# A change to a kernel

A Trainium2 kernel in raw Bass. Each change is traced through the code before it is run; then its result is given, and at the end why.

## The inputs

The reference program's inputs, by name, type and shape:

~~~text
x: float32 [32, 128, 128]
ctx_768: float32 [32, 128, 96]
L0_xattn_ln1_g: float32 [128]
L0_xattn_ln1_b: float32 [128]
L0_xattn_Wq1: float32 [128, 1024]
L0_xattn_Wk1: float32 [128, 1024]
L0_xattn_Wv1: float32 [128, 1024]
L0_xattn_Wo1: float32 [1024, 128]
L0_xattn_bo1: float32 [128]
L0_xattn_ln2_g: float32 [128]
L0_xattn_ln2_b: float32 [128]
L0_xattn_Wq2: float32 [128, 1024]
L0_xattn_Wk2: float32 [96, 1024]
L0_xattn_Wv2: float32 [96, 1024]
L0_xattn_Wo2: float32 [1024, 128]
L0_xattn_bo2: float32 [128]
L0_xattn_ln3_g: float32 [128]
L0_xattn_ln3_b: float32 [128]
L0_xattn_Wp: float32 [128, 1024]
L0_xattn_bp: float32 [1024]
L0_xattn_Wf2: float32 [512, 128]
L0_xattn_bf2: float32 [128]
L1_xattn_Wq: float32 [128, 128]
L1_xattn_bq: float32 [128]
L1_xattn_Wk: float32 [96, 128]
L1_xattn_bk: float32 [128]
L1_xattn_Wv: float32 [96, 128]
L1_xattn_bv: float32 [128]
L1_xattn_Wo: float32 [128, 128]
L1_xattn_bo: float32 [128]
L1_xattn_ln_g: float32 [128]
L1_xattn_ln_b: float32 [128]
L1_xattn_W1: float32 [128, 512]
L1_xattn_b1: float32 [512]
L1_xattn_W2: float32 [512, 128]
L1_xattn_b2: float32 [128]
L2_xattn_Wq: float32 [128, 1024]
L2_xattn_Wk: float32 [96, 1024]
L2_xattn_Wv: float32 [96, 1024]
L2_xattn_Wo: float32 [1024, 128]
L2_xattn_bo: float32 [128]
L2_xattn_gamma: float32 [128]
L2_xattn_beta: float32 [128]
L3_xattn_Wq: float32 [128, 128]
L3_xattn_Wk: float32 [128, 96]
L3_xattn_Wv: float32 [128, 96]
L3_xattn_Wo: float32 [128, 128]
L3_xattn_bo: float32 [128]
~~~

## The kernel

This version passes the check below. Parts that the changes do not touch are left out, as marked.

~~~python
from contextlib import ExitStack
from dataclasses import dataclass
import concourse.bass as bass
from concourse import mybir
FP32 = mybir.dt.float32
ALU = mybir.AluOpType
ACT = mybir.ActivationFunctionType
AX = mybir.AxisListType
BATCHES, TOKENS, DIM = 32, 128, 128
CTX = 96
HEADS = 16
WIDE = 64
NARROW = DIM // HEADS
INNER = HEADS * WIDE
EPS = 1e-5
FF_HIDDEN = 4 * DIM
# ... lines 17 to 22 stand in the diff
    def plus(self, k):
        return At(self.n + k, self.i)
    def times(self, per, k=0):
        if self.i is None:
            return per * self.n + k
        return self.i * per + (per * self.n + k)
    @property
    def index(self):
        return self.times(1)
class Ring:
    BANKS = 4
    def __init__(self, order, steps, batches, other_orders):
        self.batches = batches
        self.nth, self.fill, self.at_fill = {}, {}, []
        seen = {"act": 0, "dve": 0}
        self.per_step = dict.fromkeys(seen, 0)
        for _, _, engine in order:
            self.per_step[engine] += 1
        self.engine = {name: engine for name, _, engine in order}
        for step in steps:
            for name, lag, engine in other_orders.get(step, order):
                if 0 <= step + lag < batches:
                    seen[engine] += 1
                    self.nth[name, step + lag] = seen[engine]
                    self.fill[name, step + lag] = len(self.at_fill)
                    self.at_fill.append((engine, seen[engine]))
    def count(self, name, at):
        base = self.nth[name, at.n]
        return base if at.i is None else at.i * self.per_step[self.engine[name]] + base
    def bank(self, name, at):
        return self.fill[name, at.n] % self.BANKS
    def before(self, name, at):
        n = self.fill[name, at.n] - self.BANKS
        if n < 0:
            return None
        engine, base = self.at_fill[n]
        return engine, (base if at.i is None else at.i * self.per_step[engine] + base)
def pipeline(engine, step, first, last, steady_first, steady_last, before_loop=lambda: None):
    count = (steady_last - steady_first + 1) // 2 * 2
# ... lines 62 to 70 left out
def keep_clock(nc, to, ident, count):
    for _ in range(count):
        nc.tensor.matmul(to, ident[:, :], ident[:, :], start=True, stop=True)
def build(nc, a, out):
    ctx = ExitStack()
    with ctx:
        def sb(name, shape):
            return ctx.enter_context(nc.sbuf_tensor(name, shape, FP32))
        def sem(name):
            return ctx.enter_context(nc.semaphore(name))
        x = sb("x", [TOKENS, BATCHES, DIM])
        ctxT = sb("ctxT", [CTX + 1, BATCHES, TOKENS])
        ident = sb("ident", [128, 128])
        ones_row = CTX
        W = {}
# ... lines 86 to 94 left out
        bq = sb("bq", [128, 1])
        head_mask = sb("head_mask", [128, SLOT_HEADS])
        quad_mask = sb("quad_mask", [128, 4])
# ... lines 98 to 103 left out
        norm = {n: (sb(f"{n}_g", [DIM, 1]), sb(f"{n}_b", [DIM, 1])) for n in ("ln1", "ln2", "ln3", "L1_ln", "L2_ln")}
        bias = {n: sb(f"bias_{n}", [128, DIM]) for n in ("L0a", "L0b", "L0ff", "L1", "L1ff", "L2", "L3")}
        minus_half = sb("minus_half", [128, 1])
        eps = sb("eps", [128, 1])
# ... lines 108 to 114 left out
        loaded = {g: sem(f"loaded_{g}") for g in groups}
        stored = sem("stored")
        loads = dict.fromkeys(loaded, 0)
        def load(queue, group, dst, src):
            loads[group] += 16
            queue.dma_start(dst, src).then_inc(loaded[group], 16)
# ... lines 121 to 133 left out
        with nc.Block() as block:
            @block.sync
            def _(sp):
                load(sp, "x_early", x[:, 0:early, :], x_dram[:, 0:early, :])
                load_norm(sp, "ln1", "ln1", "L0_xattn_ln1_g", "L0_xattn_ln1_b")
                for w in ("q", "k"):
                    load(sp, "L0a_qk", W["L0a", w][:, :], a[f"L0_xattn_W{w}1"])
            @block.gpsimd
            def _(pool):
                nc.gpsimd.memset(ident[:, :], 0.0).then_inc(consts_ready, 1)
                pool.wait_ge(consts_ready, 1)
                nc.gpsimd.affine_select(out=ident[:, :], in_=ident[:, :], compare_op=ALU.not_equal, fill=1.0,
                                        base=0, pattern=[[-1, 128]], channel_multiplier=1).then_inc(consts_ready, 1)
                nc.gpsimd.memset(minus_half[:, :], -0.5).then_inc(consts_ready, 1)
                nc.gpsimd.memset(eps[:, :], EPS).then_inc(consts_ready, 1)
                pool.wait_ge(consts_ready, 4)
        def later_loads(sp):
# ... lines 151 to 155 left out
            for w in ("q", "k", "v", "o"):
                src = a[f"L3_xattn_W{w}"]
# ... lines 158 to 182 left out
        with nc.sbuf_tensor("ctx_rows", [TOKENS, BATCHES, CTX], FP32) as ctx_rows:
            with nc.allow_non_contiguous_dma(reason="a few hundred bias elements, once"):
                attention(nc, "L0a", x, x, None, W["L0a", "q"], W["L0a", "k"], W["L0a", "v"], W["L0a", "o"],
                          ident, minus_half, eps, bias["L0a"], norm["ln1"], head=WIDE, kv_rows=DIM,
                          scale=WIDE ** -0.5, waits=[(loaded["x_early"], 16), (loaded["ln1"], 16 * 2)],
                          tensor_waits=[(loaded["L0a_qk"], 16 * 2)],
                          late_weights=(loaded["L0a"], L0A_LATE), late_x=(loaded["x"], X_LATE),
                          sync_program=later_loads)
            with ExitStack() as work:
                banks = work.enter_context(nc.psum_tensor("setup_banks", [128, 8, BANK], FP32))
                block = work.enter_context(nc.Block())
                @block.gpsimd
                def _(pool):
                    nc.gpsimd.memset(ctxT[ones_row:ones_row + 1, :, :], 1.0).then_inc(mask_ready, 1)
                    pool.wait_ge(mask_ready, 1)
                    nc.gpsimd.memset(head_mask[:, :], 1.0).then_inc(mask_ready, 1)
                    steps = 2
                    for lo in (0, 64):
                        for base, sign in ((0, 1), (NARROW - 1, -1)):
                            pool.wait_ge(mask_ready, steps)
                            part = head_mask[lo:lo + 64, :]
# ... lines 204 to 207 left out
                    pool.wait_ge(mask_ready, steps)
                    nc.gpsimd.tensor_tensor(quad_mask[:, :], head_mask[:, 0:4], head_mask[:, 4:8],
                                            ALU.add).then_inc(mask_ready, 1)
                    pool.wait_ge(mask_ready, steps + 1)
                @block.tensor
                def _(pe):
                    pe.wait_ge(loaded["ctx"], 16)
                    for n in range(BATCHES // 4):
                        if n >= 4:
                            pe.wait_ge(ctx_bank_copied["act" if n % 2 else "dve"], (n - 4) // 2 + 1)
                        for k in range(4):
                            last = nc.tensor.transpose(banks[0:CTX, 4 + n % 4, 128 * k:128 * k + 128],
                                                       ctx_rows[:, 4 * n + k, :], ident[:, :])
                        last.then_inc(ctx_bank_full, 1)
                    pe.wait_ge(loaded["L3"], 16 * 5)
                    for n, (w, cols) in enumerate((("q", DIM), ("k", CTX), ("v", CTX), ("o", DIM))):
                        nc.tensor.transpose(banks[0:cols, n, 0:DIM], W["L3", w][:, 0:cols],
                                            ident[:, :]).then_inc(w3_bank_full, 1)
                def copy_ctx(n):
                    return (ctxT[0:CTX, 4 * n:4 * n + 4, :],
                            banks[0:CTX, 4 + n % 4, :].rearrange("p (b t) -> p b t", b=4))
                @block.vector
                def _(dve):
                    for n in range(0, BATCHES // 4, 2):
                        dve.wait_ge(ctx_bank_full, n + 1)
                        nc.vector.tensor_copy(*copy_ctx(n)).then_inc(ctx_bank_copied["dve"], 1)
                    for n, (w, rows) in enumerate((("q", DIM), ("k", CTX), ("v", CTX), ("o", DIM))):
                        dve.wait_ge(w3_bank_full, n + 1)
                        nc.vector.tensor_copy(W["L3", w + "T"][0:rows, :], banks[0:rows, n, 0:DIM])
                @block.scalar
                def _(act):
                    for n in range(1, BATCHES // 4, 2):
                        act.wait_ge(ctx_bank_full, n + 1)
                        nc.scalar.activation(*copy_ctx(n), ACT.Copy).then_inc(ctx_bank_copied["act"], 1)
        attention(nc, "L0b", x, x, ctxT, W["L0b", "q"], W["L0b", "k"], W["L0b", "v"], W["L0b", "o"],
                  ident, minus_half, eps, bias["L0b"], norm["ln2"], head=WIDE, kv_rows=CTX, scale=WIDE ** -0.5,
                  waits=[(loaded["L0b"], loads["L0b"])])
# ... lines 245 to 253 stand in the diff
                     kv_rows=CTX, norm=norm["L2_ln"], out_scale=WIDE ** -0.5)
        narrow = Layer("L3", W["L3", "qT"], W["L3", "kT"], W["L3", "vT"], W["L3", "oT"], bias["L3"],
                       scale=NARROW ** -0.5, kv_rows=CTX)
        wide_and_narrow(nc, wide, narrow, x, ctxT, ident, minus_half, eps, quad_mask,
                        [(loaded["L2"], loads["L2"]), (loaded["L3"], loads["L3"])], (out_dram, stored))
def attention(nc, layer, x, dst, ctxT, wq, wk, wv, wo, ident, minus_half, eps, bias_o, norm, *, head, kv_rows,
              scale, waits, tensor_waits=None, q_bias=None, head_mask=None, out_scale=1.0, late_weights=None,
              late_x=None, sync_program=None, store=None):
    wide = head == WIDE
    residual = dst is x
    self_attention = ctxT is None
    if wide:
        order = [("q0", 2, "act"), ("k0", 2, "act"), ("Wo", -1, "dve"), ("T0", 0, "act"), ("T1", 0, "act"),
                 ("q1", 2, "act"), ("k1", 2, "act"), ("T2", 0, "act"), ("T3", 0, "act"),
                 ("v0", 1, "dve"), ("v1", 1, "dve"), ("hT", 3, "dve"), ("PV0", 0, "dve"), ("PV1", 0, "dve")]
    else:
        order = [("PV0", -1, "dve"), ("hT", 3, "dve"), ("qk", 2, "act"), ("T0", 0, "act"), ("T1", 0, "act"),
                 ("Wo", -1, "dve"), ("T2", 0, "act"), ("T3", 0, "act"), ("v0", 1, "act"), ("iT", 0, "act")]
    first, last = -4, BATCHES
    steady_first, steady_last = 3, BATCHES - 5
    if wide:
        other_orders = {}
    else:
        other_orders = {t: [order[2], order[1]] + order[3:] for t in (-1, 0)}
    ring = Ring(order, range(first, last + 1), BATCHES, other_orders)
    chunks = INNER // 128
    half_rows = 64
# ... lines 281 to 283 left out
    GROUP = 4
    QUAD = DIM // 4
    SKEW = QUAD + NARROW
    def here(at, lag):
        return 0 <= at.n + lag < BATCHES
    with ExitStack() as ctx:
        def sb(name, shape):
            return ctx.enter_context(nc.sbuf_tensor(f"{layer}_{name}", shape, FP32))
        def sem(name):
            return ctx.enter_context(nc.semaphore(f"{layer}_{name}"))
        rows_h = sb("rows_h", [TOKENS, DIM])
        hT = sb("hT", [DIM, 2, TOKENS])
        cT = None if self_attention else sb("cT", [kv_rows, 2, TOKENS])
        if wide:
            qT = sb("qT", [128, 2, chunks, TOKENS])
            kT = sb("kT", [128, 2, chunks, TOKENS])
            v = sb("v", [TOKENS, 2, INNER])
            oT = sb("oT", [128, chunks, TOKENS])
        else:
            qT = sb("qT", [128, 2, TOKENS])
            kT = sb("kT", [128, 2, TOKENS])
            k_apart = sb("k_apart", [128, 2, SLOT_HEADS, TOKENS])
            v = sb("v", [TOKENS, 2, 4, 4 * SKEW])
            oT = sb("oT", [128, 1, TOKENS])
            inv_wide = sb("inv_wide", [TOKENS, 2, HEADS, NARROW])
            invT = sb("invT", [128, TOKENS])
        probs = sb("probs", [TOKENS, PROBS_0 + PROBS_1, SLOT_HEADS, TOKENS])
        probsT = sb("probsT", [TOKENS, HEADS, TOKENS])
# ... lines 312 to 314 left out
        table_loader = sb("table_loader", [TOKENS, 1])
# ... lines 316 to 318 left out
        row_max = sb("row_max", [TOKENS, 2, SLOT_HEADS])
        neg_max = sb("neg_max", [TOKENS, SLOT_HEADS])
        sums = sb("sums", [TOKENS, 2, 2, GROUP])
        inv_sum = sb("inv_sum", [TOKENS, 2, 2, GROUP])
        scores = ctx.enter_context(nc.psum_tensor(f"{layer}_scores", [TOKENS, 2, 2, GROUP, TOKENS], FP32))
        ring_banks = ctx.enter_context(nc.psum_tensor(f"{layer}_ring", [128, Ring.BANKS, BANK], FP32))
        filled = {"act": sem("ring_filled_act"), "dve": sem("ring_filled_dve")}
        emptied = {"act": sem("ring_emptied_act"), "dve": sem("ring_emptied_dve")}
# ... lines 327 to 329 left out
        rows_h_ready = sem("rows_h_ready")
        if not self_attention:
            cT_ready = sem("cT_ready")
        if residual:
            x_bias_ready = sem("x_bias_ready")
        scores_full = [sem("scores_full_0"), sem("scores_full_1")]
        max_ready = [sem("max_ready_0"), sem("max_ready_1")]
        neg_max_ready = sem("neg_max_ready")
        shifted = sem("shifted")
        exp_ready = [sem("exp_ready_0"), sem("exp_ready_1")]
        sum_ready = sem("sum_ready")
        inverted = [sem("inverted_0"), sem("inverted_1")]
        if wide:
            divided = sem("divided")
        else:
            v_cleared = sem("v_cleared")
            keys_apart = sem("keys_apart")
            inv_wide_ready = sem("inv_wide_ready")
        block = ctx.enter_context(nc.Block())
        def slot_probs(at, s):
            return probs[:, PROBS_0 + at.n % PROBS_1 if s == 1 else at.n % PROBS_0, :, :]
        def bank(name, at):
            return ring_banks[:, ring.bank(name, at), :]
        def await_filled(engine, name, at):
            engine.wait_ge(filled[ring.engine[name]], ring.count(name, at))
        def await_emptied(engine, name, at):
            engine.wait_ge(emptied[ring.engine[name]], ring.count(name, at))
        def steps(engine, step):
            def before_loop():
                if late_x:
                    engine.wait_ge(*late_x)
            pipeline(engine, step, first, last, steady_first, steady_last, before_loop)
# ... lines 362 to 364 left out
        def _(pe):
            idle_bank = scores[:, 0, 0, 0, :]
            keep_clock(nc, idle_bank, ident, START_COUNT)
            for semaphore, value in tensor_waits or waits:
                pe.wait_ge(semaphore, value)
            def start_fill(name, at):
                before = ring.before(name, at)
                if before:
                    pe.wait_ge(emptied[before[0]], before[1])
                return bank(name, at)
            def filled_by(instruction, name):
                instruction.then_inc(filled[ring.engine[name]], 1)
            def score(at, s):
                p = at.n % 2
                if wide:
                    await_emptied(pe, f"q{s}", at)
                    await_emptied(pe, f"k{s}", at)
                else:
                    pe.wait_ge(keys_apart, at.times(1, 1))
                if at.n >= 1 and s == 1:
                    pe.wait_ge(shifted, at.times(1, 0))
                for i in range(GROUP if wide else 1):
                    for r in range(2):
                        if at.n >= 1 and s == 0 and i == 0:
                            pe.wait_ge(exp_ready[0], at.times(2, r - 1))
# ... lines 390 to 434 left out
            def values(at, n):
                if late_weights and at.n == 0 and n == 0:
                    pe.wait_ge(*late_weights)
                to = start_fill(f"v{n}", at)
                cols = BANK if wide else DIM
                filled_by(nc.tensor.matmul(to[:, 0:cols], kv_source(at), wv[0:kv_rows, cols * n:cols * (n + 1)],
                                           start=True, stop=True), f"v{n}")
# ... lines 442 to 470 left out
            def transpose_h(at):
                pe.wait_ge(rows_h_ready, at.times(1, 1))
                filled_by(nc.tensor.transpose(start_fill("hT", at)[:, 0:TOKENS], rows_h[:, :], ident[:, :]), "hT")
# ... lines 474 to 540 left out
            def copied(to, src):
                nc.scalar.activation(to, src, ACT.Copy).then_inc(emptied["act"], 1)
# ... lines 543 to 572 left out
            def values(at):
                if at.n == 0:
                    act.wait_ge(v_cleared, 1)
                await_filled(act, "v0", at)
                copied(v[:, at.n % 2, :, :].rearrange("p g (j k) -> p g j k", k=SKEW)[:, :, :, 0:NARROW],
                       bank("v0", at)[:, 0:DIM].rearrange("p (g j d) -> p g j d", j=4, d=NARROW))
            def turned_probs(at, n):
                await_filled(act, f"T{n}", at)
                copied(probsT[:, GROUP * n:GROUP * (n + 1), :].rearrange("p h t -> p (h t)"), bank(f"T{n}", at))
# ... lines 582 to 619 left out
        def _(dve):
# ... lines 621 to 638 left out
            def row_maxima(at, s):
                dve.wait_ge(scores_full[s], at.times(1, 1))
                nc.vector.tensor_reduce(row_max[:, s, :], slot(s), AX.X, ALU.max).then_inc(max_ready[s], 1)
                dve.wait_ge(max_ready[s], at.times(1, 1))
            def negate_maxima(at):
                if at.n >= 1:
                    dve.wait_ge(exp_ready[0], at.times(2, 0))
                nc.vector.tensor_scalar(neg_max[:, :], row_max[:, 0, :], -scale, None,
                                        ALU.mult).then_inc(neg_max_ready, 1)
            def subtract_maxima(at):
                if not wide and at.n >= 1:
                    await_filled(dve, "T3", at.plus(-1))
                nc.vector.tensor_tensor(slot_probs(at, 1), slot(1),
                                        row_max[:, 1, :].unsqueeze(2).to_broadcast([TOKENS, SLOT_HEADS, TOKENS]),
                                        ALU.subtract).then_inc(shifted, 1)
# ... lines 654 to 675 left out
            def weighted_wide(at, s):
                await_filled(dve, f"PV{s}", at)
                nc.vector.tensor_copy(oT[:, GROUP * s:GROUP * (s + 1), :].rearrange("p c t -> p (c t)"),
                                      bank(f"PV{s}", at)).then_inc(emptied["dve"], 1)
            def weighted_narrow(at):
                await_emptied(dve, "iT", at)
                await_filled(dve, "PV0", at)
                nc.vector.tensor_tensor(oT[:, 0, :], bank("PV0", at)[:, 0:TOKENS], invT[:, :],
                                        ALU.mult).then_inc(emptied["dve"], 1)
            def turned_h(at):
                await_filled(dve, "hT", at)
                src = bank("hT", at)[:, 0:TOKENS]
                if norm is None:
                    nc.vector.tensor_copy(hT[:, at.n % 2, :], src).then_inc(emptied["dve"], 1)
                else:
                    nc.vector.tensor_scalar(hT[:, at.n % 2, :], src, norm[0][:, :], norm[1][:, :],
                                            ALU.mult, ALU.add).then_inc(emptied["dve"], 1)
            def finish(at):
                await_filled(dve, "Wo", at)
# ... lines 695 to 705 left out
                done.then_inc(emptied["dve"], 1)
# ... lines 707 to 754 left out
        def _(pool):
            for semaphore, value in waits:
                pool.wait_ge(semaphore, value)
            def inverse_deviation(at):
                p = at.n % 2
                pool.wait_ge(moments_ready, at.times(1, 1))
                if at.n >= 2:
                    pool.wait_ge(rows_h_ready, at.times(1, -1))
                nc.gpsimd.tensor_tensor(var_eps[:, p, :], moments[:, p, 1:2], eps[:, :], ALU.add).then_inc(var_ready, 1)
# ... lines 764 to 766 left out
            def copy_rows(at):
                if at.n >= 1:
                    await_filled(pool, "hT", at.plus(-1))
                nc.gpsimd.tensor_copy(rows_h[:, :], x[:, at.index, :]).then_inc(rows_h_ready, 1)
            def add_bias(at):
                if late_weights and at.n == 0:
                    pool.wait_ge(*late_weights)
                if at.n >= 2:
                    await_emptied(pool, "Wo", at.plus(-2))
                nc.gpsimd.tensor_tensor(x_bias[:, at.n % 2, :], x[:, at.index, :], bias_o[:, :],
                                        ALU.add).then_inc(x_bias_ready, 1)
            def stage_context(at):
                if at.n >= 2:
                    await_filled(pool, last_v, at.plus(-2))
                nc.gpsimd.tensor_copy(cT[0:kv_rows, at.n % 2, :],
                                      ctxT[0:kv_rows, at.index, :]).then_inc(cT_ready, 1)
            def set_keys_apart(at):
                p = at.n % 2
                await_emptied(pool, "qk", at)
                nc.gpsimd.tensor_tensor(k_apart[:, p, :, :],
                                        kT[:, p, :].unsqueeze(1).to_broadcast([128, SLOT_HEADS, TOKENS]),
                                        head_mask[:, :].unsqueeze(2).to_broadcast([128, SLOT_HEADS, TOKENS]),
                                        ALU.mult).then_inc(keys_apart, 1)
            def divide(at, s):
                pool.wait_ge(inverted[s], at.times(1, 1))
                to = slot_probs(at, s).rearrange("p (r i) k -> p r i k", r=2)
                nc.gpsimd.tensor_tensor(to, to, inv_sum[:, :, s, :].unsqueeze(3)
                                        .to_broadcast([TOKENS, 2, GROUP, TOKENS]), ALU.mult).then_inc(divided, 1)
            def step(t):
                if wide and here(t, 0):
                    divide(t, 1)
                if norm is not None and here(t, 4):
                    inverse_deviation(t.plus(4))
                if norm is None and here(t, 3):
                    copy_rows(t.plus(3))
                if not self_attention and here(t, 3) and not here(t, 1):
                    stage_context(t.plus(3))
                if not wide and here(t, 2):
                    set_keys_apart(t.plus(2))
                if residual and here(t, 1):
                    add_bias(t.plus(1))
                if wide and t.n == -1:
                    divide(t.plus(1), 0)
                if not self_attention and here(t, 3) and here(t, 1):
                    stage_context(t.plus(3))
                if wide and here(t, 1) and t.n != -1:
                    divide(t.plus(1), 0)
            steps(pool, step)
        if store is not None:
            @block.sync
            def _(sp):
                out_dram, stored = store
                for b in range(BATCHES):
# ... lines 820 to 838 stand in the diff
             ("n.PV", -3, "dve"), ("n.Wo", -3, "dve"), ("n.hT", -1, "act"), ("w.q1", 2, "act"), ("w.k1", 2, "act"),
             ("w.T2", 0, "act"), ("w.T3", 0, "act"), ("n.qk", -1, "act"), ("w.v0", 1, "dve"), ("w.v1", 1, "dve"),
             ("n.v", -2, "act"), ("w.hT", 3, "dve"), ("w.PV0", 0, "dve"), ("w.PV1", 0, "dve")]
    first, last = -4, BATCHES + 2
    steady_first, steady_last = 5, BATCHES - 5
    ring = Ring(order, range(first, last + 1), BATCHES, {})
    chunks = INNER // 128
    half_rows = 64
    GROUP = 4
    QUAD = DIM // 4
    SKEW = QUAD + NARROW
    def here(at, lag):
        return 0 <= at.n + lag < BATCHES
    with ExitStack() as ctx:
        def sb(name, shape):
            return ctx.enter_context(nc.sbuf_tensor(f"{W.name}{N.name}_{name}", shape, FP32))
        def sem(name):
            return ctx.enter_context(nc.semaphore(f"{W.name}{N.name}_{name}"))
        w_rows_h = sb("w_rows_h", [TOKENS, DIM])
        w_hT = sb("w_hT", [DIM, 2, TOKENS])
        w_cT = sb("w_cT", [W.kv_rows, 2, TOKENS])
        w_qT = sb("w_qT", [128, 2, chunks, TOKENS])
        w_kT = sb("w_kT", [128, 2, chunks, TOKENS])
        w_v = sb("w_v", [TOKENS, 2, INNER])
        w_oT = sb("w_oT", [128, chunks, TOKENS])
        w_probs = sb("w_probs", [TOKENS, 2, 2, SLOT_HEADS, TOKENS])
        w_probsT = sb("w_probsT", [TOKENS, HEADS, TOKENS])
        w_x_bias = sb("w_x_bias", [TOKENS, 2, DIM])
        stats = sb("stats", [TOKENS, 2, 6])
        wait_carrier = sb("wait_carrier", [TOKENS, 1])
        table_loader = sb("table_loader", [TOKENS, 1])
# ... lines 870 to 893 left out
        scores = ctx.enter_context(nc.psum_tensor(f"{W.name}{N.name}_scores", [TOKENS, 2, 2, GROUP, TOKENS], FP32))
        ring_banks = ctx.enter_context(nc.psum_tensor(f"{W.name}{N.name}_ring", [128, Ring.BANKS, BANK], FP32))
        filled = {"act": sem("ring_filled_act"), "dve": sem("ring_filled_dve")}
        emptied = {"act": sem("ring_emptied_act"), "dve": sem("ring_emptied_dve")}
# ... lines 898 to 917 left out
        block = ctx.enter_context(nc.Block())
        def bank(name, at):
            return ring_banks[:, ring.bank(name, at), :]
        def await_filled(engine, name, at):
            engine.wait_ge(filled[ring.engine[name]], ring.count(name, at))
        def await_emptied(engine, name, at):
            engine.wait_ge(emptied[ring.engine[name]], ring.count(name, at))
        def steps(engine, step):
            pipeline(engine, step, first, last, steady_first, steady_last)
# ... lines 927 to 931 left out
        def _(pe):
            keep_clock(nc, scores[:, 0, 0, 0, :], ident, START_COUNT)
            for semaphore, value in waits:
                pe.wait_ge(semaphore, value)
            def start_fill(name, at):
                before = ring.before(name, at)
                if before:
                    pe.wait_ge(emptied[before[0]], before[1])
                return bank(name, at)
            def filled_by(instruction, name):
                instruction.then_inc(filled[ring.engine[name]], 1)
            def w_score(at, s):
                await_emptied(pe, f"w.q{s}", at)
                await_emptied(pe, f"w.k{s}", at)
# ... lines 946 to 1123 left out
            def copied(to, src):
                nc.scalar.activation(to, src, ACT.Copy).then_inc(emptied["act"], 1)
# ... lines 1126 to 1440 left out
        def _(sp):
            out_dram, stored = store
            for b in range(BATCHES):
                await_emptied(sp, "n.Wo", At(b))
                sp.dma_start(out_dram[:, b, :], x[:, b, :]).then_inc(stored, 16)
            sp.wait_ge(stored, 16 * BATCHES)
def feed_forward(nc, layer, x, src, w_in, w_out, b_in, bias_out, norm, ident, minus_half, eps, *, gated, waits):
    SIZE = 2
    GROUPS = BATCHES // SIZE
    CHUNKS = FF_HIDDEN // 128
    add_src = src is not x
    stats_first = (-2, -1) if gated else (-2,)
    def here(at, lag):
        return 0 <= at.n + lag < GROUPS
    with ExitStack() as ctx:
        def sb(name, shape):
            return ctx.enter_context(nc.sbuf_tensor(f"{layer}_{name}", shape, FP32))
        def sem(name):
            return ctx.enter_context(nc.semaphore(f"{layer}_{name}"))
        stats = sb("stats", [TOKENS, 2, SIZE, 6])
        wait_carrier = sb("wait_carrier", [TOKENS, 1])
        table_loader = sb("table_loader", [TOKENS, 1])
# ... lines 1463 to 1465 left out
        rows_h = sb("rows_h", [TOKENS, SIZE, DIM])
        hT = sb("hT", [DIM, 2, SIZE * TOKENS])
# ... lines 1468 to 1489 left out
        block = ctx.enter_context(nc.Block())
        def steps(engine, step):
            pipeline(engine, step, -3, GROUPS - 1, 2, GROUPS - 4)
# ... lines 1493 to 1536 left out
            def step(t):
                if t.n == -1:
                    transpose_rows(t.plus(2))
                if here(t, 1):
                    expand(t.plus(1))
                if here(t, 2) and t.n != -1:
                    transpose_rows(t.plus(2))
                if here(t, 0):
                    contract(t)
# ... lines 1546 to 1564 left out
            def step(t):
                if here(t, 1):
                    activate(t.plus(1))
# ... lines 1568 to 1603 left out
            def finish(at):
                dve.wait_ge(out_full, at.times(1, 1))
                dve.wait_ge(base_ready, at.times(SIZE, SIZE))
                nc.vector.tensor_tensor(x[:, bass.ds(at.times(SIZE), SIZE), :],
                                        out_banks[:, at.n % 2, 0:SIZE * DIM].rearrange("p (k d) -> p k d", k=SIZE),
                                        base[:, at.n % 2, :, :], ALU.add).then_inc(out_added, 1)
# ... lines 1610 to 1652 left out
            def step(t):
                if here(t, 3):
                    inverse_deviation(t.plus(3))
                if here(t, 1):
                    residual(t.plus(1))
# ... lines 1658 to 1666 left out
        value = _np.ascontiguousarray(inputs[name])
# ... lines 1668 to 1672 left out
    done = _run(nc, [arrays], core_ids=[0])
    return done.results[0]["out_x"]
~~~

## The check

Each version is built for the chip and then run in the instruction-level simulator with its race detector on. The run must end, and the outputs must be finite and agree with the reference within bounds. A version can fail by a data race, a semaphore race, a deadlock, NaN or inf, wrong values, a read of memory that it has not written, or a refusal by the build. The simulator fills memory that was never written with NaN and refuses most reads of bytes that still belong to an earlier tile. The race detector takes semaphore waits and drains, with what follows from them, as order. Queue order serves between TensorE's matmuls and transposes, except in the row-tile case below; on another engine it does not order a compute instruction's write after an earlier compute instruction's read, whatever the distance. It also counts as data races, when nothing orders them, two engines on one PSUM bank and 32-partition quadrant, reads included; two matmuls from different row tiles of one tiling mode into one bank and quadrant; and two Pool instructions in which different Q7 cores both read or both write the same 16 partitions, the cores being counted from each operand's start partition. A wait on an engine's compute instruction covers its earlier compute instructions. Most reads of SBUF or PSUM bytes last written under another tensor's name are refused, padding included.

## Change 1, to the kernel above

~~~diff
--- before.py
+++ after.py
@@ -17,6 +17,19 @@
 BANK = 512
 START_COUNT = 10
 SLOT_HEADS = 8
+@dataclass
+class Layer:
+    name: str
+    wq: object
+    wk: object
+    wv: object
+    wo: object
+    bias: object
+    scale: float
+    kv_rows: int
+    norm: object = None
+    q_bias: object = None
+    out_scale: float = 1.0
 class At:
     def __init__(self, n, i=None):
         self.n, self.i = n, i
@@ -245,9 +258,9 @@
         feed_forward(nc, "L0ff", x, x, wp, wf2, bp, bias["L0ff"], norm["ln3"], ident, minus_half, eps, gated=True,
                      waits=[(loaded["L0ff"], loads["L0ff"])])
         with nc.sbuf_tensor("y", [TOKENS, BATCHES, DIM], FP32) as y:
-            attention(nc, "L1", x, y, ctxT, W["L1", "q"], W["L1", "k"], W["L1", "v"], W["L1", "o"],
-                      ident, minus_half, eps, bias["L1"], None, head=NARROW, kv_rows=CTX + 1, scale=NARROW ** -0.5,
-                      waits=[(loaded["L1"], loads["L1"])], q_bias=bq, head_mask=head_mask)
+            text = Layer("L1", W["L1", "q"], W["L1", "k"], W["L1", "v"], W["L1", "o"], bias["L1"],
+                         scale=NARROW ** -0.5, kv_rows=CTX + 1, q_bias=bq)
+            narrow_attention(nc, text, x, y, ctxT, ident, quad_mask, [(loaded["L1"], loads["L1"])])
             feed_forward(nc, "L1ff", x, y, w1, w2, b1, bias["L1ff"], norm["L1_ln"], ident, minus_half, eps, gated=False,
                          waits=[(loaded["L1"], loads["L1"])])
         wide = Layer("L2", W["L2", "q"], W["L2", "k"], W["L2", "v"], W["L2", "o"], bias["L2"], scale=1.0,
@@ -820,19 +833,280 @@
                     await_emptied(sp, "Wo", At(b))
                     sp.dma_start(out_dram[:, b, :], dst[:, b, :]).then_inc(stored, 16)
                 sp.wait_ge(stored, 16 * BATCHES)
-@dataclass
-class Layer:
-    name: str
-    wq: object
-    wk: object
-    wv: object
-    wo: object
-    bias: object
-    scale: float
-    kv_rows: int
-    norm: object = None
-    q_bias: object = None
-    out_scale: float = 1.0
+def narrow_attention(nc, N, x, dst, ctxT, ident, head_mask, waits):
+    order = [("T0", 0, "act"), ("T1", 0, "act"), ("Wo", -1, "dve"), ("T2", 0, "act"), ("T3", 0, "act"),
+             ("qk", 2, "act"), ("v", 1, "dve"), ("hT", 3, "dve"), ("PV", 0, "dve")]
+    first, last = -3, BATCHES
+    steady_first, steady_last = 3, BATCHES - 4
+    ring = Ring(order, range(first, last + 1), BATCHES, {})
+    GROUP = 4
+    QUAD = DIM // 4
+    SKEW = QUAD + NARROW
+    def here(at, lag):
+        return 0 <= at.n + lag < BATCHES
+    with ExitStack() as ctx:
+        def sb(name, shape):
+            return ctx.enter_context(nc.sbuf_tensor(f"{N.name}_{name}", shape, FP32))
+        def sem(name):
+            return ctx.enter_context(nc.semaphore(f"{N.name}_{name}"))
+        rows_h = sb("rows_h", [TOKENS, DIM])
+        hT = sb("hT", [DIM, 2, TOKENS])
+        cT = sb("cT", [N.kv_rows, 2, TOKENS])
+        qT = sb("qT", [128, 2, TOKENS])
+        kT = sb("kT", [128, 2, TOKENS])
+        k_apart = sb("k_apart", [128, 2, GROUP, TOKENS])
+        v = sb("v", [TOKENS, 2, 4, 4 * SKEW])
+        ones = sb("ones", [TOKENS, 4 * SKEW])
+        invT = sb("invT", [128, TOKENS])
+        oT = sb("oT", [128, TOKENS])
+        probs = sb("probs", [TOKENS, 2, 2, SLOT_HEADS, TOKENS])
+        probsT = sb("probsT", [TOKENS, HEADS, TOKENS])
+        table_loader = sb("table_loader", [TOKENS, 1])
+        row_max = sb("row_max", [TOKENS, 2, SLOT_HEADS])
+        neg_max = sb("neg_max", [TOKENS, GROUP])
+        scores = ctx.enter_context(nc.psum_tensor(f"{N.name}_scores", [TOKENS, 2, 2, GROUP, TOKENS], FP32))
+        ring_banks = ctx.enter_context(nc.psum_tensor(f"{N.name}_ring", [128, Ring.BANKS, BANK], FP32))
+        filled = {"act": sem("ring_filled_act"), "dve": sem("ring_filled_dve")}
+        emptied = {"act": sem("ring_emptied_act"), "dve": sem("ring_emptied_dve")}
+        rows_h_ready = sem("rows_h_ready")
+        cT_ready = sem("cT_ready")
+        scores_full = sem("scores_full")
+        max_ready = [sem("max_ready_0"), sem("max_ready_1")]
+        neg_max_ready = sem("neg_max_ready")
+        shifted = [sem("shifted_0"), sem("shifted_1")]
+        exp_biased = sem("exp_biased")
+        exp_ready = [sem("exp_ready_0"), sem("exp_ready_1")]
+        keys_apart = sem("keys_apart")
+        inverted = sem("inverted")
+        cleared = sem("cleared")
+        ones_ready = sem("ones_ready")
+        block = ctx.enter_context(nc.Block())
+        def bank(name, at):
+            return ring_banks[:, ring.bank(name, at), :]
+        def await_filled(engine, name, at):
+            engine.wait_ge(filled[ring.engine[name]], ring.count(name, at))
+        def await_emptied(engine, name, at):
+            engine.wait_ge(emptied[ring.engine[name]], ring.count(name, at))
+        def steps(engine, step):
+            pipeline(engine, step, first, last, steady_first, steady_last)
+        def by_group(tile):
+            return tile.rearrange("p (j k) -> p j k", k=SKEW)
+        @block.tensor
+        def _(pe):
+            keep_clock(nc, scores[:, 0, 0, 0, :], ident, START_COUNT)
+            for semaphore, value in waits:
+                pe.wait_ge(semaphore, value)
+            def start_fill(name, at):
+                before = ring.before(name, at)
+                if before:
+                    pe.wait_ge(emptied[before[0]], before[1])
+                return bank(name, at)
+            def filled_by(instruction, name):
+                instruction.then_inc(filled[ring.engine[name]], 1)
+            def score(at):
+                pe.wait_ge(keys_apart, at.times(1, 1))
+                if at.n >= 1:
+                    pe.wait_ge(exp_biased, at.times(1, 0))
+                    pe.wait_ge(shifted[0], at.times(1, 0))
+                    pe.wait_ge(shifted[1], at.times(1, 0))
+                p = at.n % 2
+                for g in range(4):
+                    r, s = divmod(g, 2)
+                    part = slice(QUAD * g, QUAD * (g + 1))
+                    last = nc.tensor.matmul(scores[:, s, r, :, :], qT[part, p, :], k_apart[part, p, :, :],
+                                            start=True, stop=True, tile_position=(QUAD * g, 0))
+                last.then_inc(scores_full, 1)
+            def transpose_probs(at, n):
+                s, r = divmod(n, 2)
+                if n == 0:
+                    pe.wait_ge(exp_biased, at.times(1, 1))
+                elif r == 1 - s:
+                    pe.wait_ge(exp_ready[s], at.times(1, 1))
+                to = start_fill(f"T{n}", at)
+                for i in range(GROUP):
+                    last = nc.tensor.transpose(to[:, TOKENS * i:TOKENS * (i + 1)],
+                                               probs[:, at.n % 2, s, GROUP * r + i, :], ident[:, :])
+                filled_by(last, f"T{n}")
+            def queries_keys(at):
+                await_emptied(pe, "hT", at)
+                pe.wait_ge(cT_ready, at.times(1, 1))
+                to = start_fill("qk", at)
+                nc.tensor.matmul(to[:, 0:TOKENS], N.wq[:, :], hT[:, at.n % 2, :], start=True, stop=True)
+                filled_by(nc.tensor.matmul(to[:, TOKENS:2 * TOKENS], N.wk[0:N.kv_rows, :],
+                                           cT[0:N.kv_rows, at.n % 2, :], start=True, stop=True), "qk")
+            def values(at):
+                to = start_fill("v", at)
+                filled_by(nc.tensor.matmul(to[:, 0:DIM], cT[0:N.kv_rows, at.n % 2, :], N.wv[0:N.kv_rows, 0:DIM],
+                                           start=True, stop=True), "v")
+            def weigh(at):
+                if at.n == 0:
+                    pe.wait_ge(ones_ready, 1)
+                await_emptied(pe, "v", at)
+                await_emptied(pe, "T3", at)
+                to = start_fill("PV", at)
+                for cols in (0, TOKENS):
+                    for j in range(4):
+                        for g in range(4):
+                            r, s = divmod(g, 2)
+                            what = ones[:, :] if cols else v[:, at.n % 2, g, :]
+                            last = nc.tensor.matmul(to[QUAD * g:QUAD * (g + 1), cols:cols + TOKENS],
+                                                    what[:, QUAD * j:QUAD * (j + 1)],
+                                                    probsT[:, SLOT_HEADS * s + GROUP * r + j, :],
+                                                    start=j == 0, stop=j == 3, tile_position=(0, QUAD * g))
+                filled_by(last, "PV")
+            def transpose_h(at):
+                pe.wait_ge(rows_h_ready, at.times(1, 1))
+                filled_by(nc.tensor.transpose(start_fill("hT", at)[:, 0:TOKENS], rows_h[:, :], ident[:, :]), "hT")
+            def project_out(at):
+                await_emptied(pe, "PV", at)
+                filled_by(nc.tensor.matmul(start_fill("Wo", at)[:, 0:DIM], oT[:, :], N.wo[:, :],
+                                           start=True, stop=True), "Wo")
+            def step(t):
+                if here(t, 1):
+                    score(t.plus(1))
+                if here(t, 0):
+                    transpose_probs(t, 0)
+                    transpose_probs(t, 1)
+                if here(t, -1):
+                    project_out(t.plus(-1))
+                if here(t, 0):
+                    transpose_probs(t, 2)
+                    transpose_probs(t, 3)
+                if here(t, 2):
+                    queries_keys(t.plus(2))
+                if here(t, 1):
+                    values(t.plus(1))
+                if here(t, 3):
+                    transpose_h(t.plus(3))
+                if here(t, 0):
+                    weigh(t)
+            steps(pe, step)
+        @block.scalar
+        def _(act):
+            nc.scalar.activation(table_loader[:, :], ident[:, 0:1], ACT.Exp)
+            def copied(to, src):
+                nc.scalar.activation(to, src, ACT.Copy).then_inc(emptied["act"], 1)
+            def exponentiate_biased(at):
+                act.wait_ge(neg_max_ready, at.times(1, 1))
+                for i in range(GROUP):
+                    done = nc.scalar.activation(probs[:, at.n % 2, 0, i, :], scores[:, 0, 0, i, :], ACT.Exp,
+                                                scale=N.scale, bias=neg_max[:, i:i + 1])
+                done.then_inc(exp_biased, 1)
+            def exponentiate_shifted(at, s):
+                act.wait_ge(shifted[s], at.times(1, 1))
+                part = probs[:, at.n % 2, s, GROUP * (1 - s):SLOT_HEADS, :]
+                nc.scalar.activation(part, part, ACT.Exp, scale=N.scale).then_inc(exp_ready[s], 1)
+            def projections(at):
+                p = at.n % 2
+                await_filled(act, "qk", at)
+                if at.n >= 2:
+                    act.wait_ge(keys_apart, at.times(1, -1))
+                src = bank("qk", at)
+                nc.scalar.activation(qT[:, p, :], src[:, 0:TOKENS], ACT.Identity, bias=N.q_bias[:, :])
+                copied(kT[:, p, :], src[:, TOKENS:2 * TOKENS])
+            def turned_probs(at, n):
+                await_filled(act, f"T{n}", at)
+                copied(probsT[:, GROUP * n:GROUP * (n + 1), :].rearrange("p h t -> p (h t)"), bank(f"T{n}", at))
+            def step(t):
+                if here(t, 0):
+                    for n in range(4):
+                        turned_probs(t, n)
+                if here(t, 2):
+                    projections(t.plus(2))
+                if here(t, 1):
+                    exponentiate_biased(t.plus(1))
+                    exponentiate_shifted(t.plus(1), 0)
+                    exponentiate_shifted(t.plus(1), 1)
+            steps(act, step)
+        @block.vector
+        def _(dve):
+            for semaphore, value in waits:
+                dve.wait_ge(semaphore, value)
+            nc.vector.memset(v[:, :, :, :], 0.0)
+            nc.vector.memset(ones[:, :], 0.0).then_inc(cleared, 1)
+            dve.wait_ge(cleared, 1)
+            nc.vector.memset(by_group(ones[:, :])[:, :, 0:NARROW], 1.0).then_inc(ones_ready, 1)
+            def row_maxima(at, s):
+                dve.wait_ge(scores_full, at.times(1, 1))
+                nc.vector.tensor_reduce(row_max[:, s, :], scores[:, s, :, :, :].rearrange("p r i k -> p (r i) k"),
+                                        AX.X, ALU.max).then_inc(max_ready[s], 1)
+                dve.wait_ge(max_ready[s], at.times(1, 1))
+            def negate_maxima(at):
+                if at.n >= 1:
+                    dve.wait_ge(exp_biased, at.times(1, 0))
+                nc.vector.tensor_scalar(neg_max[:, :], row_max[:, 0, 0:GROUP], -N.scale, None,
+                                        ALU.mult).then_inc(neg_max_ready, 1)
+            def subtract_maxima(at, s):
+                heads = slice(GROUP * (1 - s), SLOT_HEADS)
+                nc.vector.tensor_tensor(probs[:, at.n % 2, s, heads, :],
+                                        scores[:, s, :, :, :].rearrange("p r i k -> p (r i) k")[:, heads, :],
+                                        row_max[:, s, heads].unsqueeze(2)
+                                        .to_broadcast([TOKENS, heads.stop - heads.start, TOKENS]),
+                                        ALU.subtract).then_inc(shifted[s], 1)
+            def values(at):
+                await_filled(dve, "v", at)
+                nc.vector.tensor_copy(v[:, at.n % 2, :, :].rearrange("p g (j k) -> p g j k", k=SKEW)[:, :, :, 0:NARROW],
+                                      bank("v", at)[:, 0:DIM].rearrange("p (g j d) -> p g j d", j=4, d=NARROW)
+                                      ).then_inc(emptied["dve"], 1)
+            def divide(at):
+                await_filled(dve, "PV", at)
+                nc.vector.reciprocal(invT[:, :], bank("PV", at)[:, TOKENS:2 * TOKENS]).then_inc(inverted, 1)
+                dve.wait_ge(inverted, at.times(1, 1))
+                nc.vector.tensor_tensor(oT[:, :], bank("PV", at)[:, 0:TOKENS], invT[:, :],
+                                        ALU.mult).then_inc(emptied["dve"], 1)
+            def turned_h(at):
+                await_filled(dve, "hT", at)
+                nc.vector.tensor_copy(hT[:, at.n % 2, :], bank("hT", at)[:, 0:TOKENS]).then_inc(emptied["dve"], 1)
+            def finish(at):
+                await_filled(dve, "Wo", at)
+                nc.vector.tensor_tensor(dst[:, at.index, :], bank("Wo", at)[:, 0:DIM], N.bias[:, :],
+                                        ALU.add).then_inc(emptied["dve"], 1)
+            def step(t):
+                if here(t, 1):
+                    row_maxima(t.plus(1), 0)
+                    negate_maxima(t.plus(1))
+                if here(t, -1):
+                    finish(t.plus(-1))
+                if here(t, 1):
+                    subtract_maxima(t.plus(1), 0)
+                    row_maxima(t.plus(1), 1)
+                    subtract_maxima(t.plus(1), 1)
+                    values(t.plus(1))
+                if here(t, 3):
+                    turned_h(t.plus(3))
+                if here(t, 0):
+                    divide(t)
+            steps(dve, step)
+        @block.gpsimd
+        def _(pool):
+            for semaphore, value in waits:
+                pool.wait_ge(semaphore, value)
+            def copy_rows(at):
+                if at.n >= 1:
+                    await_filled(pool, "hT", at.plus(-1))
+                nc.gpsimd.tensor_copy(rows_h[:, :], x[:, at.index, :]).then_inc(rows_h_ready, 1)
+            def stage_context(at):
+                if at.n >= 2:
+                    await_filled(pool, "v", at.plus(-2))
+                nc.gpsimd.tensor_copy(cT[0:N.kv_rows, at.n % 2, :],
+                                      ctxT[0:N.kv_rows, at.index, :]).then_inc(cT_ready, 1)
+            def set_keys_apart(at):
+                p = at.n % 2
+                await_emptied(pool, "qk", at)
+                nc.gpsimd.tensor_tensor(k_apart[:, p, :, :],
+                                        kT[:, p, :].unsqueeze(1).to_broadcast([128, GROUP, TOKENS]),
+                                        head_mask[:, :].unsqueeze(2).to_broadcast([128, GROUP, TOKENS]),
+                                        ALU.mult).then_inc(keys_apart, 1)
+            def step(t):
+                if here(t, 3):
+                    copy_rows(t.plus(3))
+                if here(t, 3) and not here(t, 1):
+                    stage_context(t.plus(3))
+                if here(t, 2):
+                    set_keys_apart(t.plus(2))
+                if here(t, 3) and here(t, 1):
+                    stage_context(t.plus(3))
+            steps(pool, step)
 def wide_and_narrow(nc, W, N, x, ctxT, ident, minus_half, eps, head_mask, waits, store):
     order = [("w.q0", 2, "act"), ("w.k0", 2, "act"), ("n.T0", -3, "act"), ("n.T1", -3, "act"), ("w.Wo", -1, "dve"),
              ("n.T2", -3, "act"), ("n.T3", -3, "act"), ("w.T0", 0, "act"), ("w.T1", 0, "act"), ("n.iT", -3, "act"),
~~~

### Trace

1. Hunks in order.
 - `Layer` moves above `At`, with the same fields.
 - The L1 call becomes `narrow_attention(nc, text, x, y, ctxT, ident, quad_mask, ...)`. It touches `x`, `y`, `ctxT`, `quad_mask`, `bq`.
 - The old `Layer` text goes, and `narrow_attention` arrives with new SBUF tiles, four `scores` banks, four `ring_banks` banks, new semaphores, a ring order of nine fills per step, and programs for PE, ACT, DVE and Pool.

2. `Layer` placement: every use is inside a function called later, so the move has no effect. The call gives `norm=None` by default and `kv_rows=CTX + 1` = 97. `ctxT` rows 0 to 95 are copied in the setup block, and row 96 is the memset of ones there. `quad_mask` [128, 4] is written there by Pool, which waits `steps + 1` before that block ends. Its broadcast to [128, 4, 128] matches `k_apart[:, p, :, :]`. Closed.

3. Score matmuls. Does any pair of row tiles share a bank? `scores[:, s, r, :, :]` is 4 × 128 × 4 = 2048 bytes, one bank. For g = 0..3, (r, s) = (0,0), (0,1), (1,0), (1,1), so four row tiles use four banks, and each row tile returns to its own bank. The Trainium skill's PSUM page forbids different row tiles in one bank at the same time. ACT reads bank (0,0) after `neg_max_ready`, which follows the DVE reduce; DVE's `subtract_maxima(.., 0)` reads bank (0,1). Reuse waits on `exp_biased`, `shifted[0]` and `shifted[1]`. No clash.

4. `weigh`. Column tile g writes quadrant g only, j = 0..3 with `start=j == 0`. The `TOKENS` column group starts after the first group in that quadrant has finished, so a cleared bit harms nothing. The slice `32j:32j+32` of a layout with `SKEW` = 40 holds columns 40j..40j+7, at offset 8j: for j = 3, 120..127 within 96..127. Head 4g+j lands on rows 32g+8j, and `probsT` index 8s+4r+j agrees with `T{n}`. The gaps of `v` and `ones` are zeroed first. The values are right.

5. SBUF reuse.
 - `hT`: `turned_h(n)` waits for the transpose at step n-3, behind `queries_keys(n-2)` of step n-4 on PE.
 - `probs`: slot n%2 is rewritten after `scores_full` of n, issued behind T3 of n-2.
 - `v` and `oT`: each writer waits for a PE fill behind the old readers.
 - `neg_max` waits `exp_biased`; `k_apart` is rewritten after `emptied` of qk, whose fill is behind the old score.
 All ordered.

6. Ring counts per engine. Declared ACT order: T0, T1, T2, T3, qk; ACT's `step` issues the same. Declared DVE order: Wo, v, hT, PV; DVE issues `finish`, `values`, `turned_h`, `divide`. PE issues T0, T1, Wo, T2, T3, qk, v, hT, PV, as declared. In a steady step ACT empties 5 and DVE 4, so `at.i * self.per_step[...] + base` is right for the counts.

7. Ring banks in the loop. `bank` is `self.fill[name, at.n] % self.BANKS`, with `at.n` static and `at.i` ignored. That holds only if one loop trip makes a multiple of 4 fills. The loop body lines are left out, but `count = (steady_last - steady_first + 1) // 2 * 2` and the `at.n % 2` slots point to two steps per trip. Old orders have 14, 10 and 24 entries: 28, 20 and 48 per trip, all multiples of 4. The new order has 9, so 18 per trip. Does something else restore the alignment?

8. Fill numbers by hand. Prologue: step -3 gives 1 (hT), -2 gives 2, -1 gives 3, 0 gives 8 (no Wo), 1 and 2 give 9 each: 32 fills. The loop covers `count` = 26 steps from 3 to 28, 13 trips.
 - Step 3: T0 32 (bank 0), T1 33 (1), Wo 34 (2), T2 35 (3), T3 36 (0), qk 37 (1), v 38 (2), hT 39 (3), PV 40 (0).
 - Step 4: T0 41 (1), T1 42 (2), Wo 43 (3), T2 44 (0), T3 45 (1), qk 46 (2), v 47 (3), hT 48 (0), PV 49 (1).
 - Step 5 is trip two with `i` = 2 and static n = 3: T0 goes to bank 0 again, T1 to bank 1. By numbering they are fills 50 and 51, due in banks 2 and 3.

9. Waits at trip two. `before("T0", ...)` is fill 32 - 4 = 28, qk of step 2. Its ACT count is 1 + 1 + 5 × 3 = 17, plus 2 × 5 = 27: the emptying of fill 46, in bank 2. Bank 0 was last filled by hT 48, emptied as DVE count 14 + 8 = 22. T1 waits for v: DVE count 13 + 8 = 21. Bank 1 holds PV 49, emptied at count 23. Neither T0 nor T1 waits for its own bank's last reader.

10. Is that order given elsewhere? Between hT 48 and T0 of step 5, PE passes `weigh` of step 4 (waits for `v` and `T3`), `score` of n = 6 (waits `keys_apart`, `exp_biased`, `shifted[0]`, `shifted[1]`) and `exp_biased` for n = 5. The DVE-fed ones among these come from `subtract_maxima` of step 4, which DVE issues before `values`, `turned_h` and `divide` of that step. `emptied` of v at 21 also precedes `turned_h` (22) and `divide` (23). Pool's and ACT's parts rest on qk of step 4. So `turned_h` reading bank 0 and `divide` reading bank 1 are unordered against the PE transposes. PE can even overwrite PV before `divide` reads it.

11. Could a back edge synchronise the engines? The lines are left out; the passing code's cross-trip `before` counts and trip-scaled semaphores serve a loop whose engines run on independently, and nothing printed shows a barrier. The Trainium skill's PSUM page makes a TensorE write against a VectorE read in one bank and quadrant a collision even at other addresses.

12. Weighing. Addressing, masks and SBUF reuse hold. The misaligned ring is met at the first back edge, the move from step 4 to step 5, and repeats. Wrong sums could follow, but the unordered access comes first, and every wait is still satisfiable, so no hang is expected. The forecast is a data race on the ring's PSUM banks between PE's T0/T1 and DVE's reads of hT/PV.

Verdict before the run: it fails with a data race (chance of passing: 5 in 100).

### Result

The version failed with a data race.

~~~text
PsumBankConflict: PSUM bank conflict (core 0): PE WRITE(L1_ring) and the earlier DVE READ(L1_ring) both use PSUM bank 4, partitions 0-31, and nothing orders them: the earlier instruction is DVE instruction #1363 and engine PE is only synchronized with DVE instructions through #1361.
Prior Instruction I-6516 : DVE TensorCopy wait:S[L1_ring_filled_dve]>=R[DVE_tmp_6513] out=[dt.float32@L1_hT_set+128:[[256, 128], [1, 128]]] in=[dt.float32@L1_ring_set:[[2048, 128], [1, 128]]]  update:S[L1_ring_emptied_dve]++1
Current Instruction I-5745 :  PE Matmult wait:S[L1_ring_emptied_act]>=R[PE_tmp_5742] out=[dt.float32@L1_ring_set:[[2048, 128], [1, 128]]] in=[dt.float32@ident_set:[[128, 128], [1, 128]], dt.float32@L1_probs_set+2048:[[4096, 128], [1, 128]]] start_tensor_calc=True stop_tensor_calc=True is_transpose=True tile_size=(128, 128) tile_position=(0, 0) 
~~~

## Trying a fix

Steps 7 to 10 found this. PSUM bank 4 is ring bank 0; DVE #1363, writing `L1_hT`, is `turned_h`, and PE is covered only through #1361. Two steps must make a multiple of four fills; splitting `qk` gives 20 and leaves `Ring` alone.

~~~diff
--- before.py
+++ after.py
@@ -836,5 +836,5 @@
 def narrow_attention(nc, N, x, dst, ctxT, ident, head_mask, waits):
     order = [("T0", 0, "act"), ("T1", 0, "act"), ("Wo", -1, "dve"), ("T2", 0, "act"), ("T3", 0, "act"),
-             ("qk", 2, "act"), ("v", 1, "dve"), ("hT", 3, "dve"), ("PV", 0, "dve")]
+             ("q", 2, "act"), ("k", 2, "act"), ("v", 1, "dve"), ("hT", 3, "dve"), ("PV", 0, "dve")]
     first, last = -3, BATCHES
     steady_first, steady_last = 3, BATCHES - 4
@@ -931,8 +931,8 @@
                 await_emptied(pe, "hT", at)
                 pe.wait_ge(cT_ready, at.times(1, 1))
-                to = start_fill("qk", at)
-                nc.tensor.matmul(to[:, 0:TOKENS], N.wq[:, :], hT[:, at.n % 2, :], start=True, stop=True)
-                filled_by(nc.tensor.matmul(to[:, TOKENS:2 * TOKENS], N.wk[0:N.kv_rows, :],
-                                           cT[0:N.kv_rows, at.n % 2, :], start=True, stop=True), "qk")
+                filled_by(nc.tensor.matmul(start_fill("q", at)[:, 0:TOKENS], N.wq[:, :], hT[:, at.n % 2, :],
+                                           start=True, stop=True), "q")
+                filled_by(nc.tensor.matmul(start_fill("k", at)[:, 0:TOKENS], N.wk[0:N.kv_rows, :],
+                                           cT[0:N.kv_rows, at.n % 2, :], start=True, stop=True), "k")
             def values(at):
                 to = start_fill("v", at)
@@ -999,10 +999,11 @@
             def projections(at):
                 p = at.n % 2
-                await_filled(act, "qk", at)
+                await_filled(act, "q", at)
                 if at.n >= 2:
                     act.wait_ge(keys_apart, at.times(1, -1))
-                src = bank("qk", at)
-                nc.scalar.activation(qT[:, p, :], src[:, 0:TOKENS], ACT.Identity, bias=N.q_bias[:, :])
-                copied(kT[:, p, :], src[:, TOKENS:2 * TOKENS])
+                nc.scalar.activation(qT[:, p, :], bank("q", at)[:, 0:TOKENS], ACT.Identity,
+                                     bias=N.q_bias[:, :]).then_inc(emptied["act"], 1)
+                await_filled(act, "k", at)
+                copied(kT[:, p, :], bank("k", at)[:, 0:TOKENS])
             def turned_probs(at, n):
                 await_filled(act, f"T{n}", at)
@@ -1093,5 +1094,5 @@
             def set_keys_apart(at):
                 p = at.n % 2
-                await_emptied(pool, "qk", at)
+                await_emptied(pool, "k", at)
                 nc.gpsimd.tensor_tensor(k_apart[:, p, :, :],
                                         kT[:, p, :].unsqueeze(1).to_broadcast([128, GROUP, TOKENS]),
~~~

Ten fills per step make the static bank numbers repeat every trip, so each fill waits for its own bank's reader. ACT now empties six per step and DVE four, in declared order. The new risk is a circular wait: `k` waits for `Wo`, and `PV` for `q`, but both readers depend only on earlier PE work. The memory footprint is unchanged. A fault hidden after the first back edge remains possible, though the SBUF reuse chains still hold. Chance of passing: 88 in 100.

The patched version passed the check.

The run confirms that twenty fills per trip clear the race and leave no other fault that the check sees; it was not run on a chip. The patch cures the fault: static banks and `before` counts agree again. Queries and keys no longer share one fill and one handshake: each now has its own, and `PV` now waits for the reader of `q`. That a trip is two steps rests on left-out lines of `pipeline`. `Ring` still accepts a misaligned order; a guard there would help.

## Why change 1 failed

`bank` ignores `at.i` while `before` advances with it, so the fills of one loop trip must be a multiple of `BANKS`; that rule comes from the code. L1 was protected before by the ten-entry narrow order of `attention`, with 20 fills per trip. On a chip, the Trainium skill's PSUM page has such overlapping accesses raise `PSUM_COLLISION` and return wrong data, and the transpose could overwrite hT unread (not run).

The trace in hindsight. The forecast was right. Step 7 decided it, and its 14, 10 and 24 entries for the older orders recount. Steps 8 and 9 then name the very pair reported, T0 in bank 0 against hT 48, with counts 27 and 22, both correct on recount. Step 10 slips in one detail: not every DVE-fed wait comes from `subtract_maxima` of step 4, since `weigh`'s wait for `v` is fed by `values` of step 3, which is earlier still, so its conclusion stands.

Steps 7 and 11 rested partly on the left-out body of `pipeline`. The results fit two steps per trip, and the failure shows that no barrier at the back edge orders this pair. Step 10's second pair, T1 against `divide` in bank 1, is not in the message. It has the same cause, and the patched version, with 20 fills per trip, does not have it.

To carry over. When a change alters the number of fills per step in a ring whose bank is chosen from the static step only, multiply by the steps per loop trip and check that the product is a multiple of the bank count; if it is not, the emptied-waits guard a different bank from the one written.
